# Log-count masking moved from the store side to the load side of the attention phase, with out-degree work rescheduled around it

A Trainium2 kernel in raw Bass, reviewed for correctness before it was run.

## The reference

~~~python
import numpy as np
import jax
import jax.numpy as jnp
def _softmax(x, axis=-1):
    return jax.nn.softmax(x, axis=axis)
def _gelu(x):
    return jax.nn.gelu(x, approximate=True)
def _silu(x):
    return jax.nn.silu(x)
def _sigmoid(x):
    return jax.nn.sigmoid(x)
def _layernorm(x, axis=-1, eps=1e-05):
    m = jnp.mean(x, axis=axis, keepdims=True)
    v = jnp.var(x, axis=axis, keepdims=True)
    return (x - m) / jnp.sqrt(v + eps)
def _scatter_add(tgt, idx, src, axis=0):
    return tgt.at[idx].add(src)
def _segment_sum(src, seg, n):
    return jax.ops.segment_sum(src, seg, n)
kernel_name = 'mk_gnn_ffn_d2_gnn_r8_99e1e2'
def setup_inputs(seed: int=0):
    np.random.seed(seed)
    _w = jnp.asarray
    def _rec_inputs():
        import jax
        import jax.numpy as jnp
        _gk = jax.random.key(seed)
        x = -6.415e-05 + 1 * jax.random.normal(jax.random.fold_in(_gk, 1), (1250, 512), jnp.float32)
        src = jax.random.randint(jax.random.fold_in(_gk, 2), (20000,), 0, 1250, jnp.int32)
        dst = jax.random.randint(jax.random.fold_in(_gk, 3), (20000,), 0, 1250, jnp.int32)
        _o = jnp.argsort(dst, stable=True)
        src = src[_o]
        dst = dst[_o]
        return (x, src, dst)
    x, src, dst = _rec_inputs()
    def _L0_gnn_setup():
        import jax, jax.numpy as jnp
        import numpy as np
        N = 2500
        E = 31250
        B = 128
        Fin = 512
        Fqk = 512
        Fv = 512
        H = 8
        key = jax.random.key(seed)
        k1, k2, k3, k4 = jax.random.split(key, 4)
        x = jax.random.normal(k1, (N, Fin), dtype=jnp.float32)
        batch = jnp.sort(jax.random.randint(k2, (N,), 0, B)).astype(jnp.int32)
        ei = jax.random.randint(k3, (2, E), 0, N).astype(jnp.int32)
        W = jax.random.normal(k4, (Fin, 2 * Fqk + Fv), dtype=jnp.float32) / np.sqrt(Fin).astype(np.float32)
        return {'x': x, 'batch': batch, 'ei': ei, 'W': W}
    _L0_gnn_all = _L0_gnn_setup()
    _L0_gnn_in = {k: v for k, v in _L0_gnn_all.items() if k in ('W',)}
    del _L0_gnn_all
    def _L0_ffn_setup():
        import jax, jax.numpy as jnp
        import numpy as np
        E = 8
        K = 2
        D = 512
        H = 256
        EPS = 1e-06
        def _rmsnorm(x, w):
            return x * jax.lax.rsqrt(jnp.mean(x * x, axis=-1, keepdims=True) + EPS) * w
        key = jax.random.key(seed)
        ks = jax.random.split(key, 5)
        B, T = (4, 256)
        x = jax.random.normal(ks[0], (B, T, D), dtype=jnp.float32)
        gate_w = jax.random.normal(ks[1], (D, E), dtype=jnp.float32) / np.sqrt(D)
        w1 = jax.random.normal(ks[2], (E, D, H), dtype=jnp.float32) / np.sqrt(D)
        w2 = jax.random.normal(ks[3], (E, H, H), dtype=jnp.float32) / np.sqrt(H)
        w3 = jax.random.normal(ks[4], (E, H, D), dtype=jnp.float32) / np.sqrt(H)
        n1 = jnp.ones((E, H), dtype=jnp.float32)
        n2 = jnp.ones((E, H), dtype=jnp.float32)
        return {'x': x, 'gate_w': gate_w, 'w1': w1, 'w2': w2, 'w3': w3, 'n1': n1, 'n2': n2}
    _L0_ffn_all = _L0_ffn_setup()
    _L0_ffn_in = {k: v for k, v in _L0_ffn_all.items() if k in ('gate_w', 'w1', 'w2', 'w3', 'n1', 'n2')}
    del _L0_ffn_all
    def _L1_gnn_setup():
        import jax, jax.numpy as jnp
        import numpy as np
        N_NODES = 6250
        N_EDGES = 50000
        D = 512
        LN_EPS = 1e-05
        key = jax.random.key(seed)
        k0, k1, k2, k3 = jax.random.split(key, 4)
        x = jax.random.normal(k0, (N_NODES, D), dtype=jnp.float32)
        src = jax.random.randint(k1, (N_EDGES,), 0, N_NODES, dtype=jnp.int64)
        dst = jax.random.randint(k2, (N_EDGES,), 0, N_NODES, dtype=jnp.int64)
        W = jax.random.normal(k3, (D, D), dtype=jnp.float32) * 0.05
        b = jnp.zeros((D,), dtype=jnp.float32)
        gamma = jnp.ones((D,), dtype=jnp.float32)
        beta = jnp.zeros((D,), dtype=jnp.float32)
        return {'x': x, 'W': W, 'b': b, 'gamma': gamma, 'beta': beta, 'src': src, 'dst': dst}
    _L1_gnn_all = _L1_gnn_setup()
    _L1_gnn_in = {k: v for k, v in _L1_gnn_all.items() if k in ('W', 'b', 'gamma', 'beta')}
    del _L1_gnn_all
    def _L1_ffn_setup():
        import jax, jax.numpy as jnp
        import numpy as np
        EPS = 1e-09
        LN_EPS = 1e-05
        def _layernorm(x, gamma):
            x = x.astype(jnp.float32)
            mu = jnp.mean(x, axis=-1, keepdims=True)
            var = jnp.var(x, axis=-1, keepdims=True)
            return (x - mu) * jax.lax.rsqrt(var + LN_EPS) * gamma
        key = jax.random.key(seed)
        ks = jax.random.split(key, 5)
        b, n, d, e, h = (4, 1024, 512, 6, 256)
        x = jax.random.normal(ks[0], (b, n, d), dtype=jnp.float32)
        w_gating = jax.random.normal(ks[1], (d, e), dtype=jnp.float32)
        std1 = 1.0 / np.sqrt(h)
        std2 = 1.0 / np.sqrt(d)
        w1 = jax.random.uniform(ks[2], (e, d, h), jnp.float32, -std1, std1)
        w2 = jax.random.uniform(ks[3], (e, h, d), jnp.float32, -std2, std2)
        gamma = jnp.ones((d,), dtype=jnp.float32)
        return {'x': x, 'w_gating': w_gating, 'gamma': gamma, 'w1': w1, 'w2': w2}
    _L1_ffn_all = _L1_ffn_setup()
    _L1_ffn_in = {k: v for k, v in _L1_ffn_all.items() if k in ('w_gating', 'gamma', 'w1', 'w2')}
    del _L1_ffn_all
    return {'x': x, 'src': src, 'dst': dst, 'L0_gnn_W': _L0_gnn_in['W'], 'L0_ffn_gate_w': _L0_ffn_in['gate_w'], 'L0_ffn_w1': _L0_ffn_in['w1'], 'L0_ffn_w2': _L0_ffn_in['w2'], 'L0_ffn_w3': _L0_ffn_in['w3'], 'L0_ffn_n1': _L0_ffn_in['n1'], 'L0_ffn_n2': _L0_ffn_in['n2'], 'L1_gnn_W': _L1_gnn_in['W'], 'L1_gnn_b': _L1_gnn_in['b'], 'L1_gnn_gamma': _L1_gnn_in['gamma'], 'L1_gnn_beta': _L1_gnn_in['beta'], 'L1_ffn_w_gating': _L1_ffn_in['w_gating'], 'L1_ffn_gamma': _L1_ffn_in['gamma'], 'L1_ffn_w1': _L1_ffn_in['w1'], 'L1_ffn_w2': _L1_ffn_in['w2']}
def reference(x, src, dst, L0_gnn_W, L0_ffn_gate_w, L0_ffn_w1, L0_ffn_w2, L0_ffn_w3, L0_ffn_n1, L0_ffn_n2, L1_gnn_W, L1_gnn_b, L1_gnn_gamma, L1_gnn_beta, L1_ffn_w_gating, L1_ffn_gamma, L1_ffn_w1, L1_ffn_w2):
    import jax
    import jax.numpy as jnp
    def _L0_gnn_ref(x, batch, ei, W):
        import jax, jax.numpy as jnp
        import numpy as np
        N = 2500
        E = 31250
        B = 128
        Fin = 512
        Fqk = 512
        Fv = 512
        H = 8
        src, dest = (ei[0], ei[1])
        n = x.shape[0]
        Fh = Fqk // H
        Fhv = Fv // H
        scaling = float(Fh) ** (-0.5)
        qkv = x @ W
        q, k, v = jnp.split(qkv, [Fqk, 2 * Fqk], axis=-1)
        q = (q * scaling).reshape(n, H, Fh)
        k = k.reshape(n, H, Fh)
        v = v.reshape(n, H, Fhv)
        qs = q[src]
        ks = k[dest]
        vs = v[dest]
        aw = jnp.einsum('ehf,ehf->eh', qs, ks)
        m = jax.ops.segment_max(aw, src, num_segments=n)
        e = jnp.exp(aw - m[src])
        denom = jax.ops.segment_sum(e, src, num_segments=n)
        alpha = e / denom[src]
        out = jax.ops.segment_sum(alpha[:, :, None] * vs, src, num_segments=n)
        return out.reshape(n, Fv)
    def _L0_ffn_ref(x, gate_w, w1, w2, w3, n1, n2):
        import jax, jax.numpy as jnp
        import numpy as np
        E = 8
        K = 2
        D = 512
        H = 256
        EPS = 1e-06
        def _rmsnorm(x, w):
            return x * jax.lax.rsqrt(jnp.mean(x * x, axis=-1, keepdims=True) + EPS) * w
        B, T, Dm = x.shape
        xf = x.reshape(-1, Dm)
        logits = xf @ gate_w
        tk_logits, tk_idx = jax.lax.top_k(logits, K)
        gates = jax.nn.softmax(tk_logits, axis=-1)
        h1 = jax.nn.gelu(jnp.einsum('nd,edh->enh', xf, w1), approximate=False)
        h1 = _rmsnorm(h1, n1[:, None, :])
        h2 = jax.nn.gelu(jnp.einsum('enh,ehk->enk', h1, w2), approximate=False)
        h2 = _rmsnorm(h2, n2[:, None, :])
        expert_out = jnp.einsum('enh,ehd->ned', h2 + h1, w3)
        sel = jnp.take_along_axis(expert_out, tk_idx[:, :, None], axis=1)
        out = jnp.sum(gates[:, :, None] * sel, axis=1)
        return out.reshape(B, T, Dm)
    def _L1_gnn_ref(x, W, b, gamma, beta, src, dst):
        import jax, jax.numpy as jnp
        import numpy as np
        N_NODES = 6250
        N_EDGES = 50000
        D = 512
        LN_EPS = 1e-05
        n = x.shape[0]
        ones = jnp.ones(src.shape, dtype=x.dtype)
        deg_out = jnp.clip(jax.ops.segment_sum(ones, src, num_segments=n), 1.0)
        deg_in = jnp.clip(jax.ops.segment_sum(ones, dst, num_segments=n), 1.0)
        h = x * jax.lax.rsqrt(deg_out)[:, None]
        agg = jax.ops.segment_sum(h[src], dst, num_segments=n)
        h = agg * jax.lax.rsqrt(deg_in)[:, None]
        h = h @ W + b
        mu = jnp.mean(h, axis=-1, keepdims=True)
        var = jnp.mean(jnp.square(h - mu), axis=-1, keepdims=True)
        h = (h - mu) * jax.lax.rsqrt(var + LN_EPS) * gamma + beta
        return jax.nn.gelu(h, approximate=False)
    def _L1_ffn_ref(x, w_gating, gamma, w1, w2):
        import jax, jax.numpy as jnp
        import numpy as np
        EPS = 1e-09
        LN_EPS = 1e-05
        def _layernorm(x, gamma):
            x = x.astype(jnp.float32)
            mu = jnp.mean(x, axis=-1, keepdims=True)
            var = jnp.var(x, axis=-1, keepdims=True)
            return (x - mu) * jax.lax.rsqrt(var + LN_EPS) * gamma
        b, n, d = x.shape
        E = w_gating.shape[-1]
        C = max(min(n, int(n * 6.0 / E)), 4)
        raw = jnp.einsum('bnd,de->bne', x, w_gating)
        probs = jax.nn.softmax(raw, axis=-1)
        gate1 = jnp.max(probs, axis=-1)
        idx1 = jnp.argmax(probs, axis=-1)
        mask1 = jax.nn.one_hot(idx1, E, dtype=jnp.float32)
        gates_wo1 = probs * (1.0 - mask1)
        gate2 = jnp.max(gates_wo1, axis=-1)
        denom = gate1 + gate2 + EPS
        gate1 = gate1 / denom
        pos1 = (jnp.cumsum(mask1, axis=-2) - mask1) * mask1
        mask1 = mask1 * (pos1 < float(C)).astype(jnp.float32)
        mask1_flat = jnp.sum(mask1, axis=-1)
        pos1_flat = jnp.sum(pos1, axis=-1).astype(jnp.int32)
        gate1 = gate1 * mask1_flat
        combine = gate1[..., None, None] * mask1_flat[..., None, None] * jax.nn.one_hot(idx1, E, dtype=jnp.float32)[..., None] * jax.nn.one_hot(pos1_flat, C, dtype=jnp.float32)[..., None, :]
        dispatch = (combine != 0).astype(jnp.float32)
        expert_in = jnp.einsum('bnd,bnec->ebcd', x, dispatch)
        xn = _layernorm(expert_in, gamma)
        hidden = jax.nn.gelu(jnp.einsum('ebcd,edh->ebch', xn, w1), approximate=False)
        expert_out = jnp.einsum('ebch,ehd->ebcd', hidden, w2)
        out = jnp.einsum('ebcd,bnec->bnd', expert_out, combine)
        return out
    edge_index = jnp.stack([src, dst])
    batch0 = jnp.zeros((1250,), jnp.int32)
    x = x + _L0_gnn_ref(_layernorm(x, axis=-1), batch0, edge_index, L0_gnn_W)
    x = x + _L0_ffn_ref(_layernorm(x, axis=-1)[None], L0_ffn_gate_w, L0_ffn_w1, L0_ffn_w2, L0_ffn_w3, L0_ffn_n1, L0_ffn_n2)[0]
    x = x + _L1_gnn_ref(_layernorm(x, axis=-1), L1_gnn_W, L1_gnn_b, L1_gnn_gamma, L1_gnn_beta, src, dst)
    x = x + _L1_ffn_ref(_layernorm(x, axis=-1)[None], L1_ffn_w_gating, L1_ffn_gamma, L1_ffn_w1, L1_ffn_w2)[0]
    return x
_drawn_inputs = setup_inputs
def setup_inputs(seed=0):
    import zlib
    import numpy as np
    out = dict(_drawn_inputs(seed))
    spreads = {'L0_ffn_n1': (1.0, 0.2),
     'L0_ffn_n2': (1.0, 0.2),
     'L1_gnn_b': (0.0, 0.1),
     'L1_gnn_gamma': (1.0, 0.2),
     'L1_gnn_beta': (0.0, 0.1),
     'L1_ffn_gamma': (1.0, 0.6)}
    factors = {}
    for name, (base, spread) in spreads.items():
        noise = np.random.default_rng([zlib.crc32(name.encode()), seed]).standard_normal(out[name].shape)
        drawn = base * np.exp(spread * noise) if base else spread * noise
        out[name] = jnp.asarray(drawn.astype(out[name].dtype))
    for name, factor in factors.items():
        out[name] = (out[name] * factor).astype(out[name].dtype)
    return out
~~~

## The kernel before

This version passed the check below.

Parts that the change does not touch are left out, as marked.

~~~python
import math
from contextlib import ExitStack
import concourse.bass as bass
from concourse import mybir
F32 = mybir.dt.float32
BF16 = mybir.dt.bfloat16
I32 = mybir.dt.int32
U32 = mybir.dt.uint32
U16 = mybir.dt.uint16
ALU = mybir.AluOpType
ACT = mybir.ActivationFunctionType
X_AXIS = mybir.AxisListType.X
N, E = 1250, 20000
P, T = 125, 10
D, C = 512, 4
HEADS, DH = 8, 64
EP, ET = 125, 160
HALF = N // 2
SHIFT = 12
THIRD, FIELD = 418, 8
WIN = 18
GEN_WIN = 32
GROUP = 4
SLOTS = 8
WIDE, NOWHERE = 516, 1000000
SHARES = ((0, 112), (112, P))
PROJECTED_AT = ((6, 8), (8, 10), (10, 13), (13, 15), (15, 17), (17, 20), (20, 22), (22, 24), (24, 26), (26, 28))
QKV_PIECES = ((0, 4 * P), (4 * P, 8 * P), (8 * P, N))
ZEROED_AT = {0: (0, 1, 2), 1: (3,), 3: (4,), 5: (5,), 7: (6,)}
ZEROED_LATE = (7, 8, 9)
OUT_DEGREE_AT = 12
WINDOW_PARTS = ((0, 6), (6, 12), (12, 18))
NEG = -1.0e30
BIG = 10000.0
FAR = 1.0e28
PARTS = 3
PLANES_AT = 10
TM = 128
AHEAD = 3
KEPT_AHEAD = 4
COPIES = 12
BUSY_AHEAD, BUSY_GATHERED, BUSY_BETWEEN = 6, 18, 12
E0, H0, K0 = 8, 256, 2
MT0 = (K0 * N + E0 * (TM - 1)) // TM
LEAST_TILES = -(-K0 * N // TM)
E1, H1 = 6, 256
MT1 = (N + E1 * (TM - 1)) // TM
LANES = 3
LN_EPS, RMS_EPS, GATE_EPS = 1e-5, 1e-6, 1e-9
EARLY_TILES, EARLY_ROWS = 6, 7
EARLY_UNITS, EARLY_UNIT_ROWS = 2, 8
assert K0 * P * EARLY_ROWS - E0 * (TM - 1) > (EARLY_TILES - 1) * TM
assert P * EARLY_UNIT_ROWS - E1 * (TM - 1) > (EARLY_UNITS - 1) * TM
assert E == EP * ET and N == P * T and MT0 % LANES == 0
assert 2 * EP < 2 ** FIELD and 2 * THIRD < N <= 3 * THIRD and GEN_WIN * EP < 2 ** SHIFT and ET % GEN_WIN == 0
AGGREGATED = ((0, 4), (4, 8), (8, 10))
AT_ONCE = 2
TPIECES = ((0, 4), (4, 8), (8, 10))
KPIECES = ((0, 417), (417, 834), (834, N))
PAIRS = HEADS // 2
UNITS = T * PAIRS
BLOCKS = 5
ACT_BLOCKS, DVE_BLOCKS = (0, 1, 3), (2, 4)
CAP = 1280
ZEROED = E0 * CAP // TM + MT0 - K0 * N // TM
STATS_AT, ROWS_AT, LOGITS_AT, RANKS_AT = 5, 6, 7, 8
RING = []
for _u in range(UNITS):
    RING += [(_u, _b) for _b in range(BLOCKS)]
    if _u >= ROWS_AT and (_u - ROWS_AT) % PAIRS == 0:
        RING.append(("row", (_u - ROWS_AT) // PAIRS))
RING.append(("row", T - 1))
RING_AT = {entry: n for n, entry in enumerate(RING)}
def ring_at(u, b):
    return RING_AT[(u, b)]
def tile_at(u, first):
    i = (u - first) // PAIRS
    return i if u >= first and (u - first) % PAIRS == 0 and i < T else None
def above_zero(eng, sem, value):
    if not (isinstance(value, int) and value <= 0):
        eng.wait_ge(sem, value)
def gnn_moe_kernel(nc, x, src, dst, L0_gnn_W, L0_ffn_gate_w, L0_ffn_w1, L0_ffn_w2, L0_ffn_w3,
                   L0_ffn_n1, L0_ffn_n2, L1_gnn_W, L1_gnn_b, L1_gnn_gamma, L1_gnn_beta,
                   L1_ffn_w_gating, L1_ffn_gamma, L1_ffn_w1, L1_ffn_w2, out):
    counts_d = nc.dram_tensor("counts_d", (N, N), F32).ap()
    planes_d = nc.dram_tensor("planes_d", (N, N), F32).ap()
    logs_d = nc.dram_tensor("logs_d", (N, N), F32).ap()
    slots0_d = nc.dram_tensor("slots0_d", (ZEROED * TM, WIDE), F32).ap()
    x_d = nc.dram_tensor("x_d", (N, WIDE), F32).ap()
    with ExitStack() as ctx:
        def sb(name, shape, dt=F32):
            return ctx.enter_context(nc.sbuf_tensor(name, shape, dt))
        def sem(name):
            return ctx.enter_context(nc.semaphore(name))
        X = sb("X", [P, T, D])
        XN = sb("XN", [P, T, D])
        XT = sb("XT", [128, C, N])
        R_W = sb("R_W", [128, 6144])
        R_B = sb("R_B", [128, 22500])
        R_A = sb("R_A", [128, 7680])
        Wqkv = R_W[:, :].rearrange("p (c n) -> p c n", c=C)
        QT = R_B[:, 0:5000].rearrange("p (i j n) -> p i j n", i=T, j=4)
        KT = R_B[:, 5000:10000].rearrange("p (j n) -> p j n", j=4)
        LNB = [R_B[0:P, 10000 + 1264 * b:10000 + 1264 * b + N] for b in range(2)]
        SC = [[R_A[0:P, 1250 * (2 * b + h):1250 * (2 * b + h) + N] for h in range(2)] for b in range(2)]
        PT = [R_W[0:P, 2 * N * b:2 * N * b + 2 * N].rearrange("p (j n) -> p j n", j=2 * T) for b in range(2)]
        OT = [R_W[:, 4 * N + P * b:4 * N + P * b + P] for b in range(2)]
# ... lines 108 to 118 left out
        CT = R_A[0:P, 1900:1900 + N]
# ... lines 120 to 126 left out
        zero_rows = R_B[:, 17000:17000 + WIDE]
        ln_stage = [R_B[0:P, o:o + N].rearrange("p (i n) -> p i n", i=T) for o in (17600, 20200)]
        sumCT = R_B[0:P, 18900:18900 + N]
        W1E = R_B[:, 0:8192].rearrange("p (e n) -> p e n", e=E0)
# ... lines 131 to 134 left out
        WG = R_W[:, 4096:6144].rearrange("p (c n) -> p c n", c=C)
# ... lines 136 to 142 left out
        CS_A = XT[0:P, :, :]
        CS_B = XN[:, :, :].rearrange("p i d -> p (i d)")[:, 0:C * N].rearrange("p (i n) -> p i n", i=C)
        counts_of = [part[:, i, :] for part in (CS_A, CS_B) for i in range(C)]
        both_planes = [row.bitcast(BF16) for row in counts_of[0:2 * C]]
        MAIN_C = R_B[0:P, 13056:13056 + N].rearrange("p (i n) -> p i n", i=T - 2 * C)
        REST_C = R_B[0:P, 10000:10000 + N].rearrange("p (i n) -> p i n", i=T - 2 * C)
        main_of = [both[:, 0:N] for both in both_planes] + [MAIN_C[:, i, :].bitcast(BF16) for i in range(T - 2 * C)]
        rest_of = [both[:, N:2 * N] for both in both_planes] + [REST_C[:, i, :].bitcast(BF16) for i in range(T - 2 * C)]
        HS = [R_W[0:P, WIDE * k:WIDE * k + D] for k in range(3)]
        HP = [[R_B[0:P, 14308 + 768 * i + 256 * k:14564 + 768 * i + 256 * k].bitcast(BF16) for k in range(PARTS)]
              for i in range(T)]
        BIAS, GAMMA, BETA = (R_B[:, 6144 + 512 * k:6656 + 512 * k] for k in range(3))
        AGT = R_A[:, 0:C * N].rearrange("p (c n) -> p c n", c=C)
        HG = [R_B[0:P, o:o + D] for o in (8944, 9456, 21988, 8192)]
        XU = [R_A[:, 5000 + C * P * k:5000 + C * P * k + C * P].rearrange("p (c n) -> p c n", c=C) for k in range(3)]
# ... lines 158 to 160 left out
        EARLY_GATHERS = 4
# ... lines 162 to 210 left out
        ps = ctx.enter_context(nc.psum_tensor("ps", [128, 8 * 512], F32))
# ... lines 212 to 215 left out
        XR = [R_B[0:P, 13056:13056 + WIDE], R_W[0:P, 5250:5250 + WIDE], R_B[0:P, 13572:13572 + WIDE]]
# ... lines 217 to 233 left out
        names = """x_in edges_in w_in wq_in wg_in consts zero_made zeros_out idx_step idx_turned
            span_step diag_made span_sums ctl_sums ctl_ready win_made hot slots_free gen_win gen_hot
            gen_free gen_step planes_made planes_out packed_out unpacked_out ct_made ln_made ln_masked ct_turned ct_moved
            counts_out0 counts_out1 dve_chain ln_stat ln_rstd xn_made xt_turned xt_moved qkv_made
            qkv_moved s_made z_made p_made p_turned pt_moved_a pt_moved_v o_made ot_moved ot_turned
# ... lines 239 to 254 left out
        count_rows_in = [sem(f"count_rows_in{k}") for k in range(5)]
        logs_in = [sem("logs_in0"), sem("logs_in1")]
        counts_out = [s["counts_out0"], s["counts_out1"]]
        logs_out = [s["logs_out0"], s["logs_out1"]]
# ... lines 259 to 266 left out
        def _(sp):
# ... lines 268 to 278 left out
            load_qkv(2, S("w_in"))
            for k in range(1, 5):
                load_x(k)
            load_qkv(1, S("wg_in"))
            load_qkv(0, S("wq_in"))
            def move(dest, source, done):
                for a, z in SHARES:
                    sp.dma_start(dest[a:z], source[a:z]).then_inc(done, 16)
            sp.dma_start(gate_w[:, :, :], L0_ffn_gate_w.rearrange("(c p) n -> p c n", c=C)).then_inc(S("gate_in"), 16)
            sp.wait_ge(S("zero_made"), 1)
            sp.wait_ge(S("wq_in"), 16)
            def zero_tiles(k):
                a, z = 9 * k, min(9 * k + 9, ZEROED)
                sp.dma_start(slots0_d[a * TM:z * TM, :].rearrange("(t p) d -> p t d", p=TM),
                             zero_rows.unsqueeze(1).to_broadcast([TM, z - a, WIDE])).then_inc(S("zeros_out"), 16)
            for b in range(T):
                for k in ZEROED_AT.get(b, ()):
                    zero_tiles(k)
                sp.wait_ge(S("ct_moved"), 3 * b + 3)
                move(counts_d[:, b * P:b * P + P].rearrange("(i p) d -> p i d", p=P), stage[b % 2], counts_out[b % 2])
                sp.wait_ge(S("ln_masked"), b + 1)
                move(logs_d[:, b * P:b * P + P].rearrange("(i p) d -> p i d", p=P), ln_stage[b % 2], logs_out[b % 2])
            def load_logs(i):
                if i > 1:
                    sp.wait_ge(S("z_made"), 6 * PAIRS * (i - 1))
                move(LNB[i % 2], logs_d[i * P:i * P + P, :], logs_in[i % 2])
            for done in logs_out:
                sp.wait_ge(done, 16 * T)
            load_logs(1)
            for k in ZEROED_LATE:
                zero_tiles(k)
            for done in counts_out:
                sp.wait_ge(done, 16 * T)
            sp.wait_ge(S("zeros_out"), 16 * T)
            def load_counts_of(tiles):
                for i in tiles:
                    if i > 4:
                        sp.wait_ge(S("deg_out_made"), i - 4)
                        sp.wait_ge(S("planes_made"), i - 4)
                    move(count_rows[i % 5], counts_d[i * P:i * P + P, :], count_rows_in[i % 5])
            def store_planes(tiles):
                for i in tiles:
                    sp.wait_ge(S("planes_made"), i + 1)
                    sp.wait_ge(S("deg_out_made"), i + 1)
                    above_zero(sp, S("planes_out"), 32 * i)
                    move(planes_d[i * P:i * P + P, :], plane_rows[i % 2], S("planes_out"))
            load_counts_of(range(5))
            for i in range(2, 5):
                load_logs(i)
            for i in range(2):
                load_counts_of((i + 5,))
                store_planes((i,))
            load_logs(5)
            for i in range(2, 4):
                load_counts_of((i + 5,))
                store_planes((i,))
            load_logs(6)
            load_counts_of((9,))
            store_planes((4, 5, 6))
            load_logs(7)
            store_planes((7, 8))
            load_logs(8)
            store_planes((9,))
            sp.wait_ge(S("deg_out_made"), T)
            sp.wait_ge(S("planes_out"), 32 * T)
            for e in range(E0):
                sp.dma_start(W3E[:, e, :].rearrange("p (c n) -> p c n", c=2),
# ... lines 346 to 361 left out
            load_logs(9)
            sp.wait_ge(S("s_made"), 6 * 9 * PAIRS)
            load_w1e(3)
            sp.wait_ge(S("z_made"), 6 * 9 * PAIRS)
            load_w2e(4)
            load_w2e(5)
            sp.wait_ge(S("s_made"), 6 * (9 * PAIRS + 1))
            load_w1e(5)
            sp.wait_ge(S("s_made"), 6 * (9 * PAIRS + 2))
            load_w1e(6)
            sp.wait_ge(S("s_made"), 6 * (9 * PAIRS + 3))
            load_w1e(7)
            load_w2e(0)
# ... lines 375 to 399 left out
            for t in range(3, MT0 + 2):
# ... lines 401 to 404 left out
                if t < MT0:
                    load_rows0(t)
                if 7 <= t < 7 + 4 * C and t % 2:
                    load_counts((t - 7) // 2)
                if t == 4 * C + 9:
# ... lines 410 to 462 left out
        def _(pe):
# ... lines 464 to 481 left out
            def turn_counts(b):
                pe.wait_ge(S("ct_made"), b + 1)
                above_zero(pe, S("ct_moved"), 3 * b)
                for q, (a, z) in enumerate(TPIECES):
                    for i in range(a, z):
                        ins = pe.transpose(bank(2 + q, P, P, (i - a) * P), CT[:, i * P:i * P + P], ident[0:P, 0:P])
                    ins.then_inc(S("ct_turned"), 1)
            def turn_small_counts(b):
                pe.wait_ge(S("ct_made"), b + 1)
                above_zero(pe, S("ct_moved"), 3 * b)
                for q, (a, z) in enumerate(TPIECES):
                    for i in range(a, z):
                        ins = pe.transpose(small_bank(2 + q, z - a)[:, i - a, 0:P], CT_b[:, i * P:i * P + P], ident_b)
# ... lines 495 to 538 left out
            def general_group(g0, first=False, last=False):
                for k in range(GROUP):
                    pe.wait_ge(S("gen_hot"), g0 + k + 1)
                    count_halves(k, first and k == 0, last and k == GROUP - 1).then_inc(S("gen_free"), 1)
            for i in range(2):
                turn_normed(i)
# ... lines 545 to 564 left out
            def attention_and_after(planes):
                def release_ring(n):
# ... lines 567 to 569 left out
                    if u == "row":
                        pe.wait_ge(S("xt_moved"), T + b + 1)
                    elif b in ACT_BLOCKS:
                        pe.wait_ge(S("pt_moved_a"), 3 * u + ACT_BLOCKS.index(b) + 1)
                    else:
                        pe.wait_ge(S("pt_moved_v"), 2 * u + DVE_BLOCKS.index(b) + 1)
                def scores(u, thirds):
                    i, j = u // PAIRS, u % PAIRS
                    for t in thirds:
                        a, z = KPIECES[t]
# ... lines 580 to 595 left out
                def weigh_values(u):
                    j = u % PAIRS
                    above_zero(pe, S("ot_moved"), u)
                    above_zero(pe, S("x_added"), 2 * u)
# ... lines 600 to 626 left out
                def output_bank_free(u):
                    pe.wait_ge(S("ot_moved"), min(u + 1, UNITS))
                    pe.wait_ge(S("x_added"), 2 * min(u, UNITS))
                def turn_normed_row(i):
                    n = RING_AT[("row", i)]
# ... lines 632 to 652 left out
                for u in range(UNITS):
                    if 1 <= u and u + 1 < UNITS:
                        scores(u + 1, (1, 2) if u % 2 else (0, 1))
                    if tile_at(u, LOGITS_AT) is not None:
# ... lines 657 to 668 left out
                    if tile_at(u, ROWS_AT) is not None:
                        turn_normed_row(tile_at(u, ROWS_AT))
                    if u + 1 < UNITS and u % 2 == 0:
                        scores(u + 1, (2,))
                    if u + 2 < UNITS and u % 2 == 0:
                        scores(u + 2, (0,))
                    if 1 <= u:
# ... lines 676 to 795 left out
                def aggregate(i, k, c, n, b):
                    a, z = (P * i_ for i_ in AGGREGATED[n])
                    for plane in planes:
                        ins = pe.matmul(bank(b, 128, z - a), HP[i][k][:, c * 128:c * 128 + 128], (main_of, rest_of)[plane][i][:, a:z],
                                        start=i == 0 and k == 0 and plane == 0,
                                        stop=i == T - 1 and k == PARTS - 1 and plane == planes[-1])
                    return ins
                for i in range(T):
                    if i % C == 0:
                        pe.wait_ge(S(f"counts_in{i // C}"), 32 * C if i < 2 * C else 32 * len(planes))
                    for k, made in enumerate((S("hs_first"), S("hs_second"), S("hs_third"))):
                        pe.wait_ge(made, i + 1)
                        for n in range(AT_ONCE):
                            for c in range(C):
                                ins = aggregate(i, k, c, n, C * n + c)
                                if i == T - 1 and k == PARTS - 1:
                                    ins.then_inc(S("agg_made"), 1)
                def aggregate_rest(n, c):
# ... lines 814 to 858 left out
                def rank_unit(i):
                    if i and i != EARLY_UNIT_ROWS:
                        rank_rest(i - 1)
                    if i == EARLY_UNIT_ROWS:
# ... lines 863 to 967 left out
            with pe.If(all_hold):
                pe.nop().then_inc(S("slots_free"), SLOTS)
                rest_ahead()
                for b in range(T):
                    pieces = list(range(*PROJECTED_AT[b]))
                    for part, (first, last) in enumerate(WINDOW_PARTS):
                        if part < len(pieces):
                            project(pieces[part])
                        window_part(b, first, last)
                        if b and part == 1:
                            turn_small_counts(b - 1)
                project(28)
# ... lines 980 to 1002 left out
        def _(act):
            def move_packed(b):
                act.wait_ge(S("slots_free"), b * WIN + (WIN + SLOTS))
                above_zero(act, S("unpacked_out"), b)
                act.activation(packed[:, 0:THIRD], bank(b % 2, P, THIRD), ACT.Copy).then_inc(S("packed_out"), 1)
            def copy_counts(b, counts):
                act.wait_ge(S("unpacked_out"), b + 1)
                above_zero(act, S("ct_turned"), 3 * b)
                act.activation(counts, unpacked, ACT.Copy, accum_out=deg_in[:, bass.ds(b, 1)])\
                   .then_inc(S("ct_made"), 1)
            def turned_counts(q, n):
                return bank(2 + q, P, n * P).rearrange("p (i n) -> p i n", n=P)
            def turned_small_counts(q, n):
                return small_bank(2 + q, n)[:, :, 0:P]
            def counts_and_logs(b, k, turned):
                above_zero(act, counts_out[k], (b - k) * 16)
                for q, (a, z) in enumerate(TPIECES):
                    act.wait_ge(S("ct_turned"), 3 * b + q + 1)
                    act.activation(stage[k][:, a:z, :], turned(q, z - a), ACT.Copy).then_inc(S("ct_moved"), 1)
                above_zero(act, logs_out[k], (b - k) * 16)
                act.wait_ge(S("ct_moved"), 3 * b + 3)
                act.activation(ln_stage[k], stage[k], ACT.Ln, bias=tiny[0:P, :], scale=math.e)\
                   .then_inc(S("ln_made"), 1)
            def move_normed(i):
                act.wait_ge(S("xt_turned"), i + 1)
                act.activation(XT[:, :, i * P:i * P + P],
                               bank(2 + i % 2, 128, C * P).rearrange("p (c n) -> p c n", c=C), ACT.Copy)\
                   .then_inc(S("xt_moved"), 1)
            def move_projected(n):
                b = bank(5 + n % 3)
                act.wait_ge(S("qkv_made"), n + 1)
                if 2 <= n < 26:
                    m = n - 2
                    part, j, (a, z) = 1 - m // 12, m % 4, QKV_PIECES[m // 4 % 3]
                    if part:
                        act.activation(KT[:, j, a:z], b[:, 0:z - a], ACT.Copy).then_inc(S("qkv_moved"), 1)
                    else:
                        act.activation(QT[:, a // P:z // P, j, :], b[:, 0:z - a].rearrange("p (i n) -> p i n", n=P),
                                       ACT.Copy, scale=DH ** -0.5).then_inc(S("qkv_moved"), 1)
                else:
                    act.activation(XN[:, n if n < 2 else n - 24, :], b[0:P, :], ACT.Copy).then_inc(S("qkv_moved"), 1)
# ... lines 1044 to 1122 left out
            for u in range(UNITS):
                for b in ACT_BLOCKS:
                    move_block(u, b)
                if tile_at(u, ROWS_AT) is not None:
                    move_normed_row(tile_at(u, ROWS_AT))
                if u >= PLANES_AT and u % 2 == 0 and u < PLANES_AT + 2 * T:
                    main_plane((u - PLANES_AT) // 2)
                if u + 1 < UNITS:
                    exponential(u + 1, 0)
                if 1 <= u and u + 1 < UNITS:
                    move_output(u - 1)
                if u + 1 < UNITS:
# ... lines 1135 to 1212 left out
            def move_aggregate(n, c):
                a, z = (P * i for i in AGGREGATED[n])
                act.wait_ge(S("agg_made"), C * n + c + 1)
                if n == 0 and c == 0:
                    act.wait_ge(S("hs_made"), T)
                g = C * n + c
# ... lines 1219 to 1537 left out
        def _(dve):
# ... lines 1539 to 1546 left out
            dve.wait_ge(S("idx_step"), 2)
            for k, op in ((0, ALU.min), (2, ALU.max)):
                ins = dve.tensor_reduce(bounds[:, k:k + 2],
                                        idx_f[:, 1, :].rearrange("p (r e) -> p r e", r=2), X_AXIS, op)
# ... lines 1551 to 1593 left out
            dve.tensor_tensor(span_tmp[:, 4, :], span_tmp[:, 2, :], span_tmp[:, 0, :], ALU.mult)
            step(dve.tensor_reduce(spans[:, 2:3], span_tmp[:, 3, :], X_AXIS, ALU.min), 4)
            step(dve.tensor_reduce(spans[:, 3:4], span_tmp[:, 4, :], X_AXIS, ALU.max), 5)
            step(dve.tensor_tensor(spans[:, 4:5], spans[:, 3:4], spans[:, 2:3], ALU.subtract), 6)
            step(dve.tensor_scalar(spans[:, 6:7], spans[:, 2:3], float(ET - WIN), 0.0, ALU.min, ALU.max), 7)
            step(dve.tensor_copy(span_next[:, 0:2, :].rearrange("p k (q r) -> p k r q", r=2),
                                 bank(4, T, 320).rearrange("p (k r q) -> p k r q", k=2, r=2)), 8)
# ... lines 1601 to 1604 left out
            step(dve.tensor_reduce(spans[:, 5:6], span_next[:, 2:4, :].rearrange("p k t -> p (k t)"), X_AXIS,
                                   ALU.min), 11)
            step(dve.tensor_scalar(spans[:, 7:8], spans[:, 4:5], float(WIN - 1), spans[:, 5:6], ALU.is_le,
                                   ALU.mult), 12)
# ... lines 1609 to 1620 left out
                    first_moments(i - 1)
                if i >= 5:
                    first_rows(i - 3)
            dve.wait_ge(S("ctl_sums"), 1)
            link(dve.tensor_copy(ctl_f[:, 0:T], bank(4, 1, T, 320)))
            link(dve.tensor_reduce(ctl_f[:, T:T + 1], bank(4, 1, T, 336), X_AXIS, ALU.min))
            dve.tensor_copy(ctl[:, 0:T + 1], ctl_f[:, 0:T + 1]).then_inc(S("ctl_ready"), 1)
            dve.wait_ge(S("ctl_ready"), 1)
            all_hold = dve.value_load(ctl[0:1, T:T + 1], min_val=0, max_val=1)
            def unpack(b, source_sem, source_n):
                dve.wait_ge(source_sem, source_n)
                above_zero(dve, S("ct_made"), b)
                three = packed[:, 0:THIRD]
                dve.tensor_scalar(unpacked[:, 0:THIRD], three, 2 ** FIELD - 1, None, ALU.bitwise_and)
                dve.tensor_scalar(unpacked[:, THIRD:2 * THIRD], three, FIELD, 2 ** FIELD - 1,
                                  ALU.logical_shift_right, ALU.bitwise_and)
                dve.tensor_scalar(unpacked[:, 2 * THIRD:N], packed[:, 0:N - 2 * THIRD], 2 * FIELD, None,
                                  ALU.logical_shift_right).then_inc(S("unpacked_out"), 1)
            def mask_logs(b, k):
                dve.wait_ge(S("ln_made"), b + 1)
                first, rest = ln_stage[k][:, 0, :], ln_stage[k][:, 1:T, :]
                own = LN0[:, b * P:b * P + P] if isinstance(b, int) else LN0[:, bass.ds(b * P, P)]
                dve.scalar_tensor_tensor(own, first, FAR, first, ALU.mult, ALU.min)
                dve.scalar_tensor_tensor(rest, rest, FAR, rest, ALU.mult, ALU.min).then_inc(S("ln_masked"), 1)
            def hot_tile(slot, w, hot_of, width):
                dve.tensor_scalar(oh_dst[:, slot, :], iota_dst, win[:, 0, w:w + 1], None, ALU.is_equal)
                return dve.tensor_scalar(hot_of[:, slot, 0:width], iota_src[:, 0:width], win[:, 1, w:w + 1],
                                         win[:, 2, w:w + 1], ALU.is_equal, ALU.mult)
            def make_window(b, start, tiles, made, n):
                off = tile_off[0:EP, bass.ds(b, 1)] if not isinstance(b, int) else tile_off[0:EP, b:b + 1]
                dve.tensor_scalar(win[:, 0, 0:tiles], idxT[:, 1, bass.ds(start, tiles)], off, None, ALU.subtract)
                dve.tensor_copy(win[:, 1:3, 0:tiles], idxT[:, 2:4, bass.ds(start, tiles)]).then_inc(made, 1)
                dve.wait_ge(made, n)
            def hot_tiles(b, first, last):
                for k in range(first, last):
                    n = b * WIN + k
                    dve.wait_ge(S("slots_free"), n + 1)
                    hot_tile(n % SLOTS, k, oh_src, THIRD).then_inc(S("hot"), 1)
            def open_window(b):
                start = dve.value_load(ctl[0:1, b:b + 1], min_val=0, max_val=ET - WIN)
                above_zero(dve, S("hot"), b * WIN)
                make_window(b, start, WIN, S("win_made"), b + 1)
            def attention_and_after(general):
                dve.wait_ge(S("ct_turned"), 3 * T)
                def negate_scores(u, t):
                    i, j = u // PAIRS, u % PAIRS
                    a, z = KPIECES[t]
                    g = 3 * u + t
                    if t == 0:
                        if u == 0:
                            dve.wait_ge(S("ln_masked"), T)
                        elif j == 0:
                            dve.wait_ge(logs_in[i % 2], 32 * (i // 2) + 32 * (i % 2))
                        above_zero(dve, S("p_turned"), BLOCKS * (u - 1))
                        above_zero(dve, S("rden_made"), 2 * (u - 1))
                    for h in range(2):
                        dve.wait_ge(S("s_made"), 2 * g + h + 1)
                        least = neg_max[:, 2 * (u % 2) + h:2 * (u % 2) + h + 1]
                        if t:
                            dve.wait_ge(S("z_made"), 2 * (g - 1) + h + 1)
                        logs = LNB[i % 2] if i else LN0
                        dve.tensor_tensor_reduce(SC[u % 2][h][:, a:z], bank(2 * h + g % 2, P, z - a), logs[:, a:z],
                                                 -1.0, least if t else 3.0e38, ALU.add, ALU.min, least)\
                           .then_inc(S("z_made"), 1)
                def move_block(u, b):
                    dve.wait_ge(S("p_turned"), BLOCKS * u + b + 1)
                    above_zero(dve, S("o_made"), u - 1)
                    dve.tensor_copy(PT[u % 2][:, 4 * b:4 * b + 4, :],
                                    bank(4 + ring_at(u, b) % 3, P, 4 * P).rearrange("p (i n) -> p i n", n=P))\
                       .then_inc(S("pt_moved_v"), 1)
                def inverse_den(u):
                    two = slice(2 * (u % 2), 2 * (u % 2) + 2)
                    dve.wait_ge(S("p_made"), 2 * u + 2)
                    above_zero(dve, S("x_added"), 2 * (u - 1))
                    dve.reciprocal(rden[:, two], den[:, two]).then_inc(S("rden_made"), 1)
                    dve.wait_ge(S("rden_made"), 2 * u + 1)
                    dve.scalar_tensor_tensor(rden[:, two], neg_max[:, two], -0.1 * NEG, rden[:, two],
                                             ALU.is_lt, ALU.mult).then_inc(S("rden_made"), 1)
                def add_output(u):
                    i, j = u // PAIRS, u % PAIRS
                    dve.wait_ge(S("ot_turned"), u + 1)
                    dve.wait_ge(S("rden_made"), 2 * u + 2)
                    for h in range(2):
                        xa = X[:, i, (2 * j + h) * DH:(2 * j + h) * DH + DH]
                        dve.scalar_tensor_tensor(xa, bank(7, P, DH, 256 + h * DH),
# ... lines 1706 to 1728 left out
                def early_counts():
# ... lines 1730 to 1733 left out
                    link(dve.tensor_scalar(step_of, filled, -1.0, float(CAP // TM), ALU.mult, ALU.add))
                def early_owners(tiles, own, made):
                    of, first = owner_f[:, 0:tiles], base_f[:, 0:tiles]
                    link(dve.tensor_tensor(own, iotaT[:, 0:tiles].unsqueeze(2).to_broadcast([1, tiles, 8]),
                                           cnt[0:1, 2:3, :].to_broadcast([1, tiles, 8]), ALU.is_ge))
                    link(dve.tensor_reduce(of, own, X_AXIS, ALU.add))
                    link(dve.tensor_copy(owner_i[:, 0:tiles], of))
                    link(dve.tensor_tensor(own, own, cnt[0:1, 3:4, :].to_broadcast([1, tiles, 8]), ALU.mult))
                    link(dve.tensor_reduce(first, own, X_AXIS, ALU.add))
                    link(dve.tensor_tensor(first, first, iotaT[:, 0:tiles], ALU.add))
                    dve.tensor_scalar(base_i[:, 0:tiles], first, float(TM), None, ALU.mult).then_inc(made, 1)
                def early_done(tiles):
                    link(dve.tensor_scalar(ahead, ahead, float(tiles), None, ALU.min))
                    link(dve.tensor_copy(taken[:, 0:1], ahead[:, 0:1]))
                    link(dve.tensor_tensor(taken[:, 1:8], ahead[:, 1:8], ahead[:, 0:7], ALU.subtract))
# ... lines 1749 to 1761 left out
                def rest_passed(first, tiles):
                    rest, of = owner[:, 0:tiles - first, :], owner_f[:, first:tiles]
                    link(dve.tensor_tensor(rest, iotaT[:, 0:tiles - first].unsqueeze(2).to_broadcast([1, tiles - first, 8]),
                                           cnt[0:1, 2:3, :].to_broadcast([1, tiles - first, 8]), ALU.is_ge))
                    link(dve.tensor_reduce(of, rest, X_AXIS, ALU.add))
                def rest_owners(first, tiles, experts):
                    of = owner_f[:, first:tiles]
                    link(dve.tensor_scalar(of, of, float(experts - 1), None, ALU.min))
                    link(dve.tensor_copy(owner_i[:, first:tiles], of))
                def rest_shifts(first, tiles):
                    rest, base = owner[:, 0:tiles - first, :], base_f[:, first:tiles]
                    link(dve.tensor_tensor(rest, rest, cnt[0:1, 3:4, :].to_broadcast([1, tiles - first, 8]), ALU.mult))
                    link(dve.tensor_reduce(base, rest, X_AXIS, ALU.add))
                def rest_bases(first, tiles, made):
                    base = base_f[:, first:tiles]
                    link(dve.scalar_tensor_tensor(base, iotaT[:, 0:tiles - first], taken[:, 0:1], base, ALU.add, ALU.add))
                    dve.tensor_scalar(base_i[:, first:tiles], base, float(TM), None, ALU.mult).then_inc(made, 1)
                def out_degree(i):
                    dve.wait_ge(count_rows_in[i % 5], 32 * (i // 5) + 48)
                    if general:
# ... lines 1782 to 1790 left out
                for u in range(UNITS):
# ... lines 1792 to 1797 left out
                        add_output(u - 2)
                    if u % 2:
                        move_block(u, DVE_BLOCKS[0])
                    if tile_at(u, LOGITS_AT) is not None:
                        take_logits(tile_at(u, LOGITS_AT))
                    if tile_at(u, RANKS_AT) is not None:
                        take_ranks(tile_at(u, RANKS_AT))
                    if tile_at(u, STATS_AT) is not None:
                        dve.wait_ge(S("x_added"), 2 * (u - 1))
                        row_stats(X, tile_at(u, STATS_AT))
                    inverse_den(u)
                    if u + 1 < UNITS and u % 2 == 0:
                        negate_scores(u + 1, 2)
                    move_block(u, DVE_BLOCKS[1])
                    if u + 2 < UNITS and u % 2 == 0:
                        negate_scores(u + 2, 0)
                    if tile_at(u, STATS_AT) is not None:
                        normed_row(tile_at(u, STATS_AT))
                    if tile_at(u, LOGITS_AT) is not None:
                        pick_two(tile_at(u, LOGITS_AT))
                    if u >= OUT_DEGREE_AT and u % 2 == 0 and u < OUT_DEGREE_AT + 2 * T:
                        out_degree((u - OUT_DEGREE_AT) // 2)
                    if u == RANKS_AT + PAIRS * EARLY_ROWS:
                        early_counts()
                    if u == RANKS_AT + PAIRS * EARLY_ROWS + 1:
                        early_owners(EARLY_TILES, early_owner, S("slot_made"))
                    if u == RANKS_AT + PAIRS * EARLY_ROWS + 2:
                        early_done(EARLY_TILES)
                hidden_of = {}
                def first_squares(t):
                    if t == EARLY_TILES:
                        dve.wait_ge(S("slot_made"), 3)
                    hidden_of[t] = dve.value_load(owner_i[0:1, t:t + 1], min_val=0, max_val=E0 - 1) * H0
                    dve.wait_ge(S("g1_made"), t + 1)
                    above_zero(dve, S("n1_made"), t)
                    dve.tensor_tensor_reduce(sq[0], hid1[t % 2], hid1[t % 2], 1.0 / H0, RMS_EPS, ALU.mult, ALU.add,
                                             ssum[:, 0:1]).then_inc(S("ss_made"), 1)
                def first_norm(t):
                    if t == 0:
                        dve.wait_ge(S("nrm_in"), 16)
                    dve.wait_ge(S("rms_made"), t + 1)
                    above_zero(dve, S("h1_turned"), t - 2)
# ... lines 1840 to 2190 left out
            with dve.Else():
                NW = ET // GEN_WIN
# ... lines 2193 to 2234 left out
_INS = ["x", "src", "dst", "L0_gnn_W", "L0_ffn_gate_w", "L0_ffn_w1", "L0_ffn_w2", "L0_ffn_w3", "L0_ffn_n1",
        "L0_ffn_n2", "L1_gnn_W", "L1_gnn_b", "L1_gnn_gamma", "L1_gnn_beta", "L1_ffn_w_gating", "L1_ffn_gamma",
        "L1_ffn_w1", "L1_ffn_w2"]
_OUTS = [((N, D), "float32")]
def kernel(**inputs):
# ... lines 2240 to 2245 left out
    for name in _INS:
        a = _np.ascontiguousarray(inputs[name])
        arrays[f"in_{name}_dram"] = a
        args.append(nc.dram_tensor(f"in_{name}_dram", a.shape, _mybir.dt.from_np(a.dtype), kind="ExternalInput").ap())
    for i, (shape, dtype) in enumerate(_OUTS):
        dt = _mybir.dt.from_np(_np.dtype(dtype))
        args.append(nc.dram_tensor(f"out_{i}_dram", shape, dt, kind="ExternalOutput").ap())
# ... lines 2253 to 2256 left out
~~~

## The change

The log-count tiles used to be masked on VectorE in the counting phase, before they went out to `logs_d`. Now they are stored unmasked, and only the first row tile is masked there, into `LN0`. Each later tile is masked in place once it has been loaded into its `LNB` buffer, one unit before the scores need it. Log stores therefore no longer wait for VectorE, and the out-degree steps move to units that do not also carry a mask.

~~~diff
--- before.py
+++ after.py
@@ -27,9 +27,9 @@
 PROJECTED_AT = ((6, 8), (8, 10), (10, 13), (13, 15), (15, 17), (17, 20), (20, 22), (22, 24), (24, 26), (26, 28))
 QKV_PIECES = ((0, 4 * P), (4 * P, 8 * P), (8 * P, N))
 ZEROED_AT = {0: (0, 1, 2), 1: (3,), 3: (4,), 5: (5,), 7: (6,)}
 ZEROED_LATE = (7, 8, 9)
-OUT_DEGREE_AT = 12
+OUT_DEGREE_OF = {u: n for n, u in enumerate((12, 15, 16, 19, 20, 23, 24, 27, 28, 31))}
 WINDOW_PARTS = ((0, 6), (6, 12), (12, 18))
 NEG = -1.0e30
 BIG = 10000.0
 FAR = 1.0e28
@@ -295,9 +295,9 @@
                 for k in ZEROED_AT.get(b, ()):
                     zero_tiles(k)
                 sp.wait_ge(S("ct_moved"), 3 * b + 3)
                 move(counts_d[:, b * P:b * P + P].rearrange("(i p) d -> p i d", p=P), stage[b % 2], counts_out[b % 2])
-                sp.wait_ge(S("ln_masked"), b + 1)
+                sp.wait_ge(S("ln_made"), b + 1)
                 move(logs_d[:, b * P:b * P + P].rearrange("(i p) d -> p i d", p=P), ln_stage[b % 2], logs_out[b % 2])
             def load_logs(i):
                 if i > 1:
                     sp.wait_ge(S("z_made"), 6 * PAIRS * (i - 1))
@@ -321,8 +321,9 @@
                     sp.wait_ge(S("planes_made"), i + 1)
                     sp.wait_ge(S("deg_out_made"), i + 1)
                     above_zero(sp, S("planes_out"), 32 * i)
                     move(planes_d[i * P:i * P + P, :], plane_rows[i % 2], S("planes_out"))
+            sp.wait_ge(S("ln_masked"), T)
             load_counts_of(range(5))
             for i in range(2, 5):
                 load_logs(i)
             for i in range(2):
@@ -1019,8 +1020,9 @@
                 for q, (a, z) in enumerate(TPIECES):
                     act.wait_ge(S("ct_turned"), 3 * b + q + 1)
                     act.activation(stage[k][:, a:z, :], turned(q, z - a), ACT.Copy).then_inc(S("ct_moved"), 1)
                 above_zero(act, logs_out[k], (b - k) * 16)
+                above_zero(act, S("ln_masked"), b - 1)
                 act.wait_ge(S("ct_moved"), 3 * b + 3)
                 act.activation(ln_stage[k], stage[k], ACT.Ln, bias=tiny[0:P, :], scale=math.e)\
                    .then_inc(S("ln_made"), 1)
             def move_normed(i):
@@ -1637,12 +1639,11 @@
                 dve.tensor_scalar(unpacked[:, 2 * THIRD:N], packed[:, 0:N - 2 * THIRD], 2 * FIELD, None,
                                   ALU.logical_shift_right).then_inc(S("unpacked_out"), 1)
             def mask_logs(b, k):
                 dve.wait_ge(S("ln_made"), b + 1)
-                first, rest = ln_stage[k][:, 0, :], ln_stage[k][:, 1:T, :]
+                first = ln_stage[k][:, 0, :]
                 own = LN0[:, b * P:b * P + P] if isinstance(b, int) else LN0[:, bass.ds(b * P, P)]
-                dve.scalar_tensor_tensor(own, first, FAR, first, ALU.mult, ALU.min)
-                dve.scalar_tensor_tensor(rest, rest, FAR, rest, ALU.mult, ALU.min).then_inc(S("ln_masked"), 1)
+                dve.scalar_tensor_tensor(own, first, FAR, first, ALU.mult, ALU.min).then_inc(S("ln_masked"), 1)
             def hot_tile(slot, w, hot_of, width):
                 dve.tensor_scalar(oh_dst[:, slot, :], iota_dst, win[:, 0, w:w + 1], None, ALU.is_equal)
                 return dve.tensor_scalar(hot_of[:, slot, 0:width], iota_src[:, 0:width], win[:, 1, w:w + 1],
                                          win[:, 2, w:w + 1], ALU.is_equal, ALU.mult)
@@ -1666,12 +1667,10 @@
                     i, j = u // PAIRS, u % PAIRS
                     a, z = KPIECES[t]
                     g = 3 * u + t
                     if t == 0:
-                        if u == 0:
-                            dve.wait_ge(S("ln_masked"), T)
-                        elif j == 0:
-                            dve.wait_ge(logs_in[i % 2], 32 * (i // 2) + 32 * (i % 2))
+                        if j == 0:
+                            dve.wait_ge(S("ln_masked"), T + i)
                         above_zero(dve, S("p_turned"), BLOCKS * (u - 1))
                         above_zero(dve, S("rden_made"), 2 * (u - 1))
                     for h in range(2):
                         dve.wait_ge(S("s_made"), 2 * g + h + 1)
@@ -1681,8 +1680,12 @@
                         logs = LNB[i % 2] if i else LN0
                         dve.tensor_tensor_reduce(SC[u % 2][h][:, a:z], bank(2 * h + g % 2, P, z - a), logs[:, a:z],
                                                  -1.0, least if t else 3.0e38, ALU.add, ALU.min, least)\
                            .then_inc(S("z_made"), 1)
+                def mask_tile(i):
+                    dve.wait_ge(logs_in[i % 2], 32 * (i // 2) + 32 * (i % 2))
+                    dve.scalar_tensor_tensor(LNB[i % 2], LNB[i % 2], FAR, LNB[i % 2], ALU.mult, ALU.min)\
+                       .then_inc(S("ln_masked"), 1)
                 def move_block(u, b):
                     dve.wait_ge(S("p_turned"), BLOCKS * u + b + 1)
                     above_zero(dve, S("o_made"), u - 1)
                     dve.tensor_copy(PT[u % 2][:, 4 * b:4 * b + 4, :],
@@ -1814,10 +1817,12 @@
                     if tile_at(u, STATS_AT) is not None:
                         normed_row(tile_at(u, STATS_AT))
                     if tile_at(u, LOGITS_AT) is not None:
                         pick_two(tile_at(u, LOGITS_AT))
-                    if u >= OUT_DEGREE_AT and u % 2 == 0 and u < OUT_DEGREE_AT + 2 * T:
-                        out_degree((u - OUT_DEGREE_AT) // 2)
+                    if u % PAIRS == 1 and u // PAIRS + 1 < T:
+                        mask_tile(u // PAIRS + 1)
+                    if u in OUT_DEGREE_OF:
+                        out_degree(OUT_DEGREE_OF[u])
                     if u == RANKS_AT + PAIRS * EARLY_ROWS:
                         early_counts()
                     if u == RANKS_AT + PAIRS * EARLY_ROWS + 1:
                         early_owners(EARLY_TILES, early_owner, S("slot_made"))
~~~

## The check

The check is the build for the chip, then a run in the instruction-level simulator with its race detector on. The run must end, and the outputs must be finite and agree with the reference within bounds. The ways it can end:

A. it passes
B. a data race: two accesses to the same memory (SBUF, PSUM or DRAM) that nothing orders, a PSUM bank conflict among them
C. a semaphore race: a wait that different increments can meet, or an increment or clear that is not ordered with a wait and can change what the wait sees
D. deadlock or hang: instructions wait on each other for ever, whether the build finds the cycle, the simulator stops, or the run times out
E. NaN or inf turns up in an output or on the way
F. wrong values: finite, but they differ from the reference by more than the check allows
G. a read of memory that was never written or still holds another tile's data, or an access out of bounds
H. the build refuses the kernel: no space, an operand or instruction that the hardware rules do not allow, or a check of the builder such as low-precision accumulation
I. the chip stops the program with an error

## The review, before the run

**Counts on `ln_masked`.** `mask_logs` gives one increment for each of ten trips. `mask_tile` gives one for each of tiles 1 to 9, because `u // PAIRS + 1 < T` drops u=37. The total is 19. `dve.wait_ge(S("ln_masked"), T + i)` asks for 10 at tile 0 and 19 at tile 9. All increments come from VectorE in program order, so none can stand in for another.

**Mask before use.** `mask_tile(i)` runs at the end of u=4(i-1)+1. The first `negate_scores(4*i, 0)` is the `u + 2` call at u=4i-2, one unit later. The wait there covers the same-engine read-after-write, and later reads follow it in program order.

**`LNB` reuse.**
- Each load adds 32 to `logs_in`. The thresholds for i=1..5 are 32, 32, 64, 64, 96, which match the loads per parity.
- `load_logs(i)` waits for `z_made` at 24(i-1), so tile i-2 has been masked and read before it is overwritten.
- The load covers all 1250 columns, so the in-place mask reads nothing unwritten.

**`ln_stage` reuse.**
- The store now waits on `ln_made`, and `mask_logs` reads row 0 concurrently. Both only read.
- ScalarE's rewrite for b waits on `logs_out[k]` and on `ln_masked` at b-1, which is `mask_logs(b-2)`, the last VectorE reader of that slot.
- The old `logs_out` wait implied the same mask, so no new cycle appears.

**Regions loaded after the counting phase.**
- The old loop left SP behind every mask. `sp.wait_ge(S("ln_masked"), T)` restores that before `load_counts_of(range(5))`.
- Only `load_logs(1)` and the late zero stores precede it. `LNB[1]` is columns 11264..12514, clear of `ln_stage` at 17600 and 20200. It cannot overlap `LN0`, because tile 0 may read `LN0` while that load lands.
- Earlier VectorE work is ordered through `unpacked_out`, `ct_made`, `ct_turned` and `ln_made`.

**Deadlock through SP order.** `mask_tile` makes VectorE wait one unit earlier than before, while odd out-degree steps move one unit later.

| Mask | Unit | Needs before its load | Met at |
|---|---|---|---|
| 5 | 17 | `deg_out_made` 2 | u=15 |
| 6 | 21 | 4 | u=19 |
| 7 | 25 | 7 | u=24 |
| 8 | 29 | 9 | u=28 |
| 9 | 33 | 10 | u=31 |

The `main_plane` steps those stores need sit at ScalarE units 12, 16, 22, 26 and 28. Each `z_made` threshold concerns units already negated by then.

In the other direction, if `main_plane(n)` waits for store n-2, odd n now depends on VectorE units 15, 19, 23 and 27. ScalarE reaches those steps at 16, 20, 24 and 28. VectorE at u needs only ScalarE's work up to u, so the margin is one unit but the order is acyclic.

The hidden SP lines before `load_logs(9)` could hold a late wait. The visible layout suggests only early `W1E` pieces there, over query tiles finished by u=27.

**Numerics.** The same `min(x*FAR, x)` is applied to the same fp32 values after a DRAM round trip. The in-place form was already used for `rest`. No PSUM access changes.

**Schedule table.** `OUT_DEGREE_OF` has ten distinct keys, maps 0..9 in order, and is never earlier than the old schedule. No remaining use of `OUT_DEGREE_AT` is visible.

**Least trusted place.** `above_zero(act, S("ln_masked"), b - 1)` in the general branch. The `isinstance(b, int)` tests show that b can be a runtime value there, and `above_zero` then always emits the wait. If that loop starts at 0, the first threshold is -1, which could hang or be rejected by a range check. In the static branch, b=0 and b=1 are skipped.

The random edges average 2000 per destination tile, or 16 edge tiles against a window of 18, with a deviation near 42. `all_hold` should be true, so the general branch is built but not run. `b - k` already builds in the same function, so `b - 1` should too.

Chances: A 0.87, B 0.03, C 0.01, D 0.04, E 0.01, F 0.01, G 0.01, H 0.02, I 0.00.

Forecast: A

## The result

The version passed the check. It also gave the right result on a Trainium2 chip.

## Which parts matter

Each of these was run through the same check:

- the change without its part at lines 299 to 299 (from `sp.wait_ge(S("ln_masked"), b + 1)`) of the kernel before: passed the check
- the change without its part at lines 1641 to 1644 (from `first, rest = ln_stage[k][:, 0, :], ln_stage[k][:, 1:T, :]`) of the kernel before: failed with a data race ("RaceCondition: Single-core race (core 0) / WRITE(R_B) without proper synchronization with prior op READ(R_B) that updates logs_out0 to 16, but this WRITE only waited on logs_out0 >= 0. The prior op is SDMA packets on HWDGE queue of SP (qSPDynamicHW) engines 0,1,2,3,4,5,6,7,8,9,10,11,12,13,14,15 (#17 on engine 0). / Prior Instruction I-73 :  SP DMACopy wait:S[ln_made]>=1 out=[dt.float32@logs_d_set:[[1250, 112], [156250, 10], [1, 125]]] in=[dt.float32@R_B_set+17600:[[22500, 112], [125, 10], [1, 125]]] queue=qSPDynamicHW mode=Copy oob_is_err=True cce_op=Alu")
- the change without its part at lines 1670 to 1673 (from `if u == 0:`) of the kernel before: passed the check

## Why

The change splits one mask into two jobs and moves most of it past a DRAM round trip. Five points carry it.

**Store against mask on `ln_stage`.** The store's own wait is now `sp.wait_ge(S("ln_made"), b + 1)`, so it may read the stage while VectorE is in `mask_logs`. That is safe because `mask_logs` no longer writes the stage: it reads `first` and writes `own`, a slice of `LN0`.

One run decides this. With the old `mask_logs` put back, including its in-place write to `rest`, the check stopped on a race. A WRITE to `R_B` had waited only on `logs_out0 >= 0`, against the store I-73. I-73 waits on `ln_made>=1` and reads at column 17600, so it belongs to trip b=0. The tool text does not name the writer. The in-place `rest` write fits, since `mask_logs` has no wait on `logs_out`.

The converse run kept the old `ln_masked` wait on the store and passed. The weaker wait is therefore not needed for correctness.

**Mask exactly once.** By arithmetic, any clearly negative logarithm multiplied twice by `FAR = 1.0e28` leaves the fp32 range. Masking both before the store and after the load would give -inf. Not run as a separate fault: the variant that masked twice was stopped by the race first.

**Reuse after the counting phase.**
- Formerly a finished store implied a finished mask. Now it does not.
- ScalarE therefore gained `above_zero(act, S("ln_masked"), b - 1)`, which covers `mask_logs(b - 2)`, the last VectorE reader of that slot.
- SP gained `sp.wait_ge(S("ln_masked"), T)` before `load_counts_of(range(5))`.
- Leaving out either one was not run. Where `count_rows` lies is in omitted lines.

**Load, mask, use of `LNB`.** `mask_tile(i)` waits for its load with thresholds 32, 32, 64, 64 and so on, which match 32 per load in each parity. It runs at u=4(i-1)+1, and the first reader, `negate_scores(4*i, 0)`, is called at u=4i-2. The counts on `ln_masked` are 10 + 9 = 19, and the largest wait is 10 + 9.

With the old waits restored in `negate_scores`, the check still passed. The new wait there is not what the check depends on. VectorE's program order and the other waits between are the likely cover, but no run separates them.

**Deadlock by program order.** On SP, `store_planes((7, 8))` waits for nine `deg_out_made` steps and comes before `load_logs(8)`. On VectorE, the ninth step (n=8) is at u=28 and `mask_tile(8)`, which waits for that load, is at u=29. The step comes first, so this pair forms no cycle.

Within one unit `mask_tile` precedes `out_degree`. Had n=8 been placed at u=29, VectorE would have waited for a load that SP held back for a step VectorE had not yet reached. Not run.

The evidence does not settle the general branch: no output shows which branch executed.

## On a chip

The full version also gave the right result on a Trainium2 chip. The variant with the old waits in `negate_scores` is shown only in the simulator. The VectorE skill page warns that a back-to-back same-engine read-after-write without a semaphore can read stale data on trn2, and reports that one intervening VectorE op removed this in the cases it measured; by the code, several ops stand between the mask and its first reader.

## The review in hindsight

The forecast was right. The deciding step was the one on `ln_stage`: "The store now waits on `ln_made`, and `mask_logs` reads row 0 concurrently. Both only read." The run with the old `mask_logs` confirms it, since restoring the write produced a race against that very store.

The unit table for SP's program order against VectorE's new wait was also sound. It paired each of masks 5 to 9 with the out-degree step that gates its load.

The claim "The wait there covers the same-engine read-after-write" is true of the code. The run with the old waits restored in `negate_scores` passed, so the check does not depend on that wait. The review's least trusted place, the threshold in the general branch, was not isolated by any run.

## What to carry to other kernels

When a store is released earlier, check that everything that runs between the old and the new release point only reads the stored buffer; here the old in-place write, put back in one run, became a race. Find every place where the store's completion used to stand for other work as well, and check that each has its own wait now. The skill page measured stale same-engine reads where nothing stood between the two ops, and says that AWS's compiler treats such a read as needing a semaphore, so look at what lies between the two before calling a wait either vital or redundant.
